# A change to a kernel

A Trainium2 kernel in raw Bass for eight cores. Each change is traced through the code before it is run; then its result is given, and at the end why.

## The inputs

The reference program's inputs, by name, type and shape, before any split over the cores:

~~~text
x: float32 [16, 128, 256]
ctx_512: float32 [16, 128, 64]
L0_xattn_Wc: float32 [256, 256]
L0_xattn_bc: float32 [256]
L0_ffn_gate_w: float32 [8, 256]
L0_ffn_w1: float32 [8, 256, 176]
L0_ffn_w3: float32 [8, 256, 176]
L0_ffn_w2: float32 [8, 176, 256]
L0_ffn_sw1: float32 [256, 352]
L0_ffn_sw3: float32 [256, 352]
L0_ffn_sw2: float32 [352, 256]
L1_ffn_router_w: float32 [256, 32]
L1_ffn_router_bias: float32 [32]
L1_ffn_w_gate: float32 [32, 256, 128]
L1_ffn_w_up: float32 [32, 256, 128]
L1_ffn_w_down: float32 [32, 128, 256]
L1_ffn_sw_gate: float32 [256, 256]
L1_ffn_sw_up: float32 [256, 256]
L1_ffn_sw_down: float32 [256, 256]
L2_xattn_Wq: float32 [256, 256]
L2_xattn_Wkv_expand: float32 [512, 64]
L2_xattn_Wout: float32 [256, 256]
L2_ffn_w_gate_up: float32 [2048, 256]
L2_ffn_w_proj: float32 [256, 1024]
L3_ffn_gate_w: float32 [8, 256]
L3_ffn_gate_bias: float32 [8]
L3_ffn_shared_gw: float32 [704, 256]
L3_ffn_shared_dw: float32 [256, 352]
L3_ffn_up_w: float32 [8, 352, 256]
L3_ffn_down_w: float32 [8, 256, 176]
~~~

## The kernel

This version passes the check below. Parts that the changes do not touch are left out, as marked.

~~~python
from collections import namedtuple
from contextlib import ExitStack
import numpy as np
import concourse.bass as bass
from concourse import mybir
from concourse.alu_op_type import AluOpType as ALU
F32 = mybir.dt.float32
F32R = mybir.dt.float32r
BF16 = mybir.dt.bfloat16
ACT = mybir.ActivationFunctionType
AX = mybir.AxisListType.X
CORES = 8
P = 128
NT = 2
T = NT * P
D = 256
KD = D // P
CD = 64
UNITS = 2 * NT
# ... lines 20 to 25 left out
STRIP = 32
class Attention:
    def __init__(self, name, index, d, ng, own_kv, src, to_x, stats, keys, step):
        self.name, self.index, self.d, self.ng, self.slot = name, index, d, ng, P // ng
# ... lines 30 to 35 left out
        self.unit, self.step = UNITS * index, step
ATT = {
    "A0": Attention("A0", 0, 16, 2, False, "x", False, 0, "A0", 0),
    "A1": Attention("A1", 1, 8, 4, False, "x", True, 2, "A1", 8),
    "A2": Attention("A2", 2, 16, 2, True, "q", False, None, "A2", 24),
    "A3": Attention("A3", 3, 8, 4, False, "x", True, 6, "A1", 32),
}
def order(ng):
    res = [("T", 0, 0), ("K", 3, 0), ("F", 0, 0), ("F", 0, 1), ("T", 1, 0), ("K", 1, 0)]
    res += [e for s in range(2, ng) for e in (("F", 0, s), ("K", 1, 0))] + [("F", 1, 0), ("R", 0, 0), ("K", 1, 0), ("F", 1, 1)]
    for n in range(UNITS):
        beside = [("F", 1, s) for s in range(2, ng)] + [("T", 2, 0)] if n == 0 else []
        beside += [("R", n + 1, 0)] if n + 1 < UNITS else []
        beside += [("F", n + 2, s) for s in range(ng)] + [("T", n + 3, 0)] if n + 2 < UNITS else []
        each = -(-len(beside) // ng)
        for s in range(ng):
            res += [("S", n, s)] + [e for e in beside[s * each:(s + 1) * each] if e[1] < UNITS]
# ... lines 53 to 56 left out
            if s == 1 and n:
                res.append(("O", n - 1, 0))
    return res + [("P", UNITS - 1, ng - 1), ("O", UNITS - 1, 0)]
# ... lines 60 to 65 left out
def with_quant(stages, chunks, start):
# ... lines 67 to 69 left out
    at = [start + round(j * (len(stages) - 1 - start) / n) for j in range(n)]
    res = []
    for i, e in enumerate(stages):
        res.append(e)
        for j in range(n):
            if at[j] == i:
# ... lines 76 to 78 left out
def with_second_product(stages):
    return [("T", 0, 0), ("W", 0, 0)] + stages[1:]
# ... lines 81 to 83 left out
N_TQ = (N_GU + 8 * D) // TQ_C
# ... lines 85 to 87 left out
TQ_F0, TQ_A1, TQ_F1 = 3, 0, 7
BEFORE_A2 = TQ_F0 + TQ_A1 + TQ_F1
ORDER = {"A0": with_others(order(2), [("H", i, 0) for i in range(SPLIT_IN_A0)] + [("L", 0, 0)], H_START, H_EVERY),
         "A1": with_others(with_quant(order(4), range(TQ_F0, TQ_F0 + TQ_A1), 4), [("H", i, 0) for i in F1_EARLY], 18, 12),
         "A2": with_quant(with_second_product(order(2)), range(BEFORE_A2, N_TQ), 0), "A3": with_others(order(4), [("H", i, 0) for i in F3_EARLY], 8, 12)}
TURNED = {a: [e[:2] for e in ORDER[a] if e[0] in ("T", "R", "O", "Qs")] for a in ORDER}
# ... lines 94 to 99 left out
NBQ = 8
W_UP, W_DOWN, W_C = KD * P, 2 * KD * P, 2 * KD * P + D
class Experts:
    def __init__(self, blocks, step, w, stats, route):
        self.n, self.step, self.w, self.stats, self.route = blocks, step, w, stats, route
F0 = Experts(NB8, 0, 0, 1, 0)
F1 = Experts(NB32, NB8, NB8, 3, 1)
F2 = Experts(NBQ, NB8 + NB32, None, 5, None)
F3 = Experts(NB8, NB8 + NB32 + NBQ, NB8 + NB32, 7, 2)
FFN = {"F0": F0, "F1": F1, "F2": F2, "F3": F3}
NW = 2 * NB8 + NB32
IDLE_START, IDLE_KEYS = 9, 3
# ... lines 112 to 118 stand in the diff
LAG = 2
AHEAD = RING - LAG - 1
HALF_E = 32
GRAIN = 16
TURN_AT = 4
EARLY = range(AHEAD, RING)
def blocks_of_step(n):
    between, after, downs = [], [], []
    spread, down = 2, 2
# ... lines 128 to 147 left out
def weighed(f):
    return f in (F0, F3)
LIN_N = {"gate0": 8, "router1": 32, "gate3": 8, "wc": 256, "wq": 256, "wkv": 512, "wout": 256}
LIN_K = {k: 1 if k == "wkv" else KD for k in LIN_N}
LIN_AT = {k: sum(LIN_N[j] * LIN_K[j] for j in list(LIN_N)[:i]) for i, k in enumerate(LIN_N)}
LW_C = sum(LIN_N[k] * LIN_K[k] for k in LIN_N)
ROUTER_C = LIN_AT["wc"]
TURNS = ["wc", "F0", "F1", "wq", "wout", "F2", "F3"]
TURN_LN = {"F0": 1, "F1": 3, "wq": 4, "F2": 5, "F3": 7}
PRODUCTS = ["wc", "F0", "F1", "wq", "wout", "F3"]
ROUTER = {"F0": "gate0", "F1": "router1", "F3": "gate3"}
FIRST_TILE_EARLY = ("F1", "F3")
# ... lines 160 to 163 left out
KEYS2_UNITS = range(KEYS2_AT + 4, KEYS2_AT + 4 + 3 * UNITS, 3)
SEMAPHORES = (
    "ld_x0 ld_x1 ld_c ld_b ld_lw st_out0 st_out1 const ident mask pad lwh lwl chain "
    "bn ag ve rs ep "
    "ln_xn ln_t ln_hi ln_lo ln_mm ln_out wcb "
    "re wgt wts wtt wtk sel sw "
    "kx kt k2 vu kv_t kv_hi kv_mm kv_out ku_hi ku ku_t k2own "
    "axn qh qhi qlo tq q1 f mx rq q2 st ex pv ot tb rd on o qpad "
    "w0 w1 w2 w3 d0 d1 d2 d3 d4 d5 d6 d7 whi wlo gate gu sil mul wb ah al dn y ones sq sg ss ms rms acc half xhalf "
# ... lines 173 to 179 stand in the diff
        eng.wait_ge(semaphore, value)
def build(nc, x, ctx, lw, bias_c, bias_r, bias_g, wb, qw, out):
    stack = ExitStack()
    with stack:
        def sb(name, shape, dt=F32, where=stack):
            return where.enter_context(nc.sbuf_tensor(name, shape, dt))
        X = sb("X", [P, NT, D])
        CTX = sb("CTX", [P, NT, CD])
        XN = sb("XN", [P, NT, D])
        AO = sb("AO", [P, NT, D])
        XT = sb("XT", [P, 2, KD, T], F32R)
        LW = sb("LW", [P, LW_C])
        RW = sb("RW", [P, 2, ROUTER_C], F32R)
        XW = sb("XW", [P, KD, T])
        CT = sb("CT", [CD, T])
# ... lines 195 to 197 left out
        WD = sb("WD", [P, RING, D])
        IDENT = sb("IDENT", [P, P])
# ... lines 200 to 206 left out
        BC = sb("BC", [P, D])
# ... lines 208 to 215 left out
        WTS = sb("WTS", [P, NT, P], F32R)
        WT = sb("WT", [P, T], F32R)
# ... lines 218 to 226 left out
        QX = sb("QX", [P, UNITS, BANK], F32R)
        KS1 = {"A1": sb("KS1_A1", [P, UNITS, 4 * P], F32R)}
        VU = {"A1": sb("VU_A1", [P, UNITS, 4, STRIP])}
        WQ = sb("WQ", [P, N_GU + NBQ * D], F32R)
        KU = sb("KU", [P, 2, BANK], F32R)
        KK = sb("KK", [P, NT, D])
        KX = KU[:, 0]
        with ExitStack() as first_keys:
            KS1["A0"] = sb("KS1_A0", [P, UNITS, 2 * P], F32R, first_keys)
            VU["A0"] = sb("VU_A0", [P, UNITS, 2, STRIP], F32, first_keys)
        KS2 = sb("KS2", [P, UNITS, 4, 2, P], F32R)
        VU["A2"] = sb("VU_A2", [P, UNITS, 8, STRIP])
# ... lines 239 to 243 left out
        SIL = sb("SIL", [P, 3, T])
        AV = sb("AV", [P, HELD, T])
        AH = sb("AH", [P, 3, T], F32R)
        AL = sb("AL", [P, 3, T], F32R)
        sb("UNUSED", [P, 10 * BANK - (9 + HELD) * T])
        QA = sb("QA", [P, 2, TQ_C])
        QU, QG, QS, QD, QM = (sb(f"Q{n}", [P, 2, TQ_C], BF16) for n in "UGSDM")
        SQ = sb("SQ", [P, 2, T])
        SQ_SUM = sb("SQ_SUM", [P, T])
        B = [stack.enter_context(nc.psum_tensor(f"B{i}", [P, BANK], F32)) for i in range(8)]
        S = Semaphores(*(stack.enter_context(nc.semaphore(n)) for n in SEMAPHORES))
        WSEM = (S.w0, S.w1, S.w2, S.w3)
        DSEM = (S.d0, S.d1, S.d2, S.d3, S.d4, S.d5, S.d6, S.d7)
        def step_of(idx):
            return idx if idx < F3.w else idx + NBQ
        def turn_at(name):
            return NT * TURNS.index(name)
        def turn_bank(name, t):
            return B[(6 if name in FFN else 0) + t]
        def low_at(name):
            return NT * [n for n in TURNS if n in FFN].index(name)
        def xn_at(name):
            return NT * list(TURN_LN).index(name)
        def mm_at(name):
            return sum(1 if p in FFN else NT for p in PRODUCTS[:PRODUCTS.index(name)])
        def out_at(name):
            return sum(NT for p in PRODUCTS[:PRODUCTS.index(name)] if p not in FFN)
        def routed_at(f, i):
            return max(0, i - 2) + (NB8 - 2 if f is F3 else 0)
        def low_done(idx):
            return S.wlo, idx + 1
        def tokens(t):
            return bass.ts(t, P)
# ... lines 277 to 279 left out
            return view.rearrange("p (g j d) -> p j g d", g=a.ng, j=4)
        def turned_before(a, k):
            stage, n = TURNED[a.name][k - 2]
            return {"T": S.q1, "R": S.q2, "O": S.o, "Qs": S.q_s}[stage], (0 if stage == "Qs" else a.unit) + n + 1
        def quant_stages(f, i):
            if f not in QUANT_AT:
                return []
            steps, first = QUANT_AT[f]
            return [(stage, first + steps.index(i - late)) for stage, late in QUANT_STEPS if i - late in steps]
        def router_bank(name):
# ... lines 290 to 295 stand in the diff
        @block.sync
        def _(sp):
            sp.dma_start(X[:, 0], x[0]).then_inc(S.ld_x0, 16)
            sp.dma_start(CTX[:], ctx.rearrange("b p d -> p b d")).then_inc(S.ld_c, 16)
            sp.dma_start(X[:, 1], x[1]).then_inc(S.ld_x1, 16)
            def weights(idx):
                if idx >= RAW:
                    sp.wait_ge(*low_done(idx - RAW))
                sp.dma_start(WS[:, idx % RAW], wb[idx][:, 0:W_DOWN]).then_inc(WSEM[idx % RAW], 16)
# ... lines 305 to 308 left out
            def quant_load(c):
                ge(sp, S.q_g, c - 1)
                sp.dma_start(QA[:, c % 2], qw[:, bass.ts(c, TQ_C)]).then_inc((S.ld_q0, S.ld_q1)[c % 2], 16)
            for idx in range(RAW):
                weights(idx)
            sp.dma_start(LW[:], lw).then_inc(S.ld_lw, 16)
# ... lines 315 to 317 left out
            for idx in range(RAW, NW):
# ... lines 319 to 326 left out
                for c in range(2, N_TQ):
                    before = c - 2
                    if before < TQ_F0:
                        after = QUANT_AT[F0][0][before] + 3 + AHEAD + RAW
                    elif before < TQ_F0 + TQ_A1:
                        after = F0.n - 1 + AHEAD + RAW
                    elif before < BEFORE_A2:
                        after = F1.w + QUANT_AT[F1][0][before - TQ_F0 - TQ_A1] + 3 + AHEAD + RAW
                    else:
                        after = F1.w + F1.n - 1 + AHEAD + RAW
# ... lines 337 to 346 left out
        def _(pool):
# ... lines 348 to 352 left out
            def identity():
                const(nc.gpsimd.memset(IDENT[:], 0.0))
                nc.gpsimd.affine_select(out=IDENT[:], in_=IDENT[:], compare_op=ALU.not_equal, fill=1.0, base=0,
                                        pattern=[[-1, P]], channel_multiplier=1).then_inc(S.ident, 1)
                const(nc.gpsimd.memset(HALF[:], -0.5))
            def causal_mask(n):
                held, of_query, of_key = ((KK, 1, -1), (AO, -1, 1))[n]
# ... lines 360 to 367 left out
            def zero_keys(name):
                nc.gpsimd.memset(KS1[name][:].bitcast(F32), 0.0).then_inc(S.pad, 1)
                const(nc.gpsimd.memset(VU[name][:], 0.0))
            def values(name):
                a = ATT[name]
                pool.wait_ge(S.ld_c, 16)
                of_ctx = CTX[:].rearrange("p b (u g d) -> p (b u) g d", u=2, g=a.ng)
                nc.gpsimd.memset(VU[name][:, :, :, a.d:a.d + 1], 1.0)
                nc.gpsimd.tensor_copy(VU[name][:, :, :, 0:a.d], of_ctx).then_inc(S.vu, 1)
            def own_values_zero():
                a = ATT["A2"]
                const(nc.gpsimd.memset(VU["A2"][:], 0.0))
                nc.gpsimd.memset(VU["A2"][:, :, :, a.d:a.d + 1], 1.0).then_inc(S.vu, 1)
            def own_keys_zero(n):
                done = nc.gpsimd.memset(KS2[:, n].bitcast(F32), 0.0)
                if n == UNITS - 1:
                    done.then_inc(S.pad, 1)
            def housekeeping(i):
                if i == HOUSE_AT:
                    pool.wait_ge(S.o, UNITS)
# ... lines 388 to 393 left out
                if 0 <= i - HOUSE_AT - 3 < UNITS:
                    own_keys_zero(i - HOUSE_AT - 3)
            def own_keys(n):
                a, b, u, k = ATT["A2"], n // 2, n % 2, n % 2
                src, dst = heads(KK[:, b, bass.ts(u, P)], a), slots(KU[:, k], a)
                if n == 0:
                    pool.wait_ge(S.kt, 2)
                    pool.wait_ge(S.kv_mm, NT)
                    nc.gpsimd.memset(KU[:].bitcast(F32), -1.0).then_inc(S.pad, 1)
                    pool.wait_ge(S.pad, 4)
                pool.wait_ge(S.kv_out, b + 1)
# ... lines 405 to 410 left out
            def query_pads(a):
                ge(pool, S.rq, a.unit)
                for n in range(UNITS):
                    last = nc.gpsimd.memset(slots(QX[:, n], a)[:, :, :, a.rows:].bitcast(F32), 0.0)
                last.then_inc(S.qpad, 1)
            def split_low(idx):
                pool.wait_ge(S.whi, idx + 1)
                for half in range(2):
                    cols = bass.ts(half, W_UP)
# ... lines 420 to 422 left out
            def routers_low():
                pool.wait_ge(S.lwh, 1)
                nc.gpsimd.tensor_tensor(RW[:, 1], LW[:, 0:ROUTER_C], RW[:, 0].bitcast(F32), ALU.subtract).then_inc(S.lwl, 1)
# ... lines 426 to 448 left out
            def beside_attention(a):
                for stage, n, _ in ORDER[a]:
# ... lines 451 to 455 left out
                    if (a, stage, n) == ("A1", "O", 1):
                        root(3, 0)
            def group_ones():
                nc.gpsimd.memset(GROUP[:], 0.0).then_inc(S.group, 1)
                for g in range(P // TQ_G):
                    pool.wait_ge(S.group, g + 1)
                    nc.gpsimd.memset(GROUP[bass.ts(g, TQ_G), bass.ts(g, TQ_G)], 1.0).then_inc(S.group, 1)
                pool.wait_ge(S.group, 1 + P // TQ_G)
            def experts(f):
                for i in range(f.n):
# ... lines 466 to 468 left out
                    if f is F0:
                        housekeeping(i)
                    if f is F1:
                        if i in KEYS2_UNITS:
                            own_keys(KEYS2_UNITS.index(i))
            identity()
            query_pads(ATT["A0"])
# ... lines 476 to 483 left out
            pool.wait_ge(S.qh, UNITS)
            for t in range(NT):
                nc.gpsimd.tensor_tensor(X[:, t], X[:, t], BC[:], ALU.add).then_inc(S.wcb, 1)
            zero_keys("A1")
            values("A1")
# ... lines 489 to 491 left out
            pool.wait_ge(S.ln_xn, xn_at("F0") + NT)
# ... lines 493 to 498 left out
            experts(F0)
            query_pads(ATT["A1"])
            for t in range(NT):
                root(2, t)
            beside_attention("A1")
            root(3, 1)
            experts(F1)
            query_pads(ATT["A2"])
            for t in range(NT):
                root(4, t)
            beside_attention("A2")
# ... lines 510 to 514 left out
            query_pads(ATT["A3"])
# ... lines 516 to 521 left out
            experts(F3)
        @block.scalar
        def _(act):
            def split_high(idx):
# ... lines 526 to 528 left out
                nc.scalar.copy(WH[:, idx % RING], WS[:, idx % RAW]).then_inc(S.whi, 1)
            def routers_high():
                act.wait_ge(S.ld_lw, 16)
                nc.scalar.copy(RW[:, 0], LW[:, 0:ROUTER_C]).then_inc(S.lwh, 1)
            def keys(name, bank):
                a = ATT[name]
                act.wait_ge(S.kt, key_index(name) + 1)
                act.wait_ge(S.pad, key_index(name) + 1)
                for g in range(a.ng):
                    row = slice(g * a.slot, g * a.slot + a.rows + 1)
                    last = nc.scalar.copy(KS1[name][row, :, bass.ts(g, P)],
                                          bank[row].rearrange("p (n k) -> p n k", n=UNITS))
# ... lines 541 to 547 left out
            def rounded_mask(n):
                act.wait_ge(S.mask, 2)
                nc.scalar.copy((MQ, MK)[n][:], (KK, AO)[n][:].rearrange("p t d -> p (t d)")).then_inc(S.mask, 1)
            def high(name, *tiles):
                for t in tiles or range(NT):
                    act.wait_ge(S.ln_t, turn_at(name) + t + 1)
                    nc.scalar.copy(XT[:, 0, :, tokens(t)] if name in FFN else XW[:, :, tokens(t)], turn_bank(name, t)[:, 0:D].rearrange("p (c q) -> p c q", c=KD)).then_inc(S.ln_hi, 1)
            def query_high(a, xbase, n):
                b, u = n // 2, n % 2
                if n == 0:
                    act.wait_ge(S.qpad, a.index + 1)
                if a.src == "x":
                    act.wait_ge(S.axn, xbase + n + 1)
                    src = XN[:, b, bass.ts(u, P)]
                else:
                    act.wait_ge(S.ln_out, out_at("wq") + b + 1)
                    src = AO[:, b, bass.ts(u, P)]
                nc.scalar.copy(slots(QX[:, n], a)[:, :, :, 2 * a.d:3 * a.d], heads(src, a)).then_inc(S.qhi, 1)
# ... lines 566 to 575 left out
            def attention(a, xbase=None):
                query_high(a, xbase, 0)
                if a.index == 0:
                    keys("A0", B[0])
                for stage, n, s in ORDER[a.name]:
                    u0, q0 = a.unit + n, a.step + n * a.ng
                    if stage == "T":
                        act.wait_ge(S.tq, u0 + 1)
                        if n >= 2:
                            act.wait_ge(S.f, q0 - a.ng)
                        nc.scalar.copy(QXT1[:, n % 2], B[4 + TURNED[a.name].index(("T", n)) % 2][:]).then_inc(S.q1, 1)
                        if n + 1 < UNITS:
                            query_high(a, xbase, n + 1)
                    if stage == "R":
                        act.wait_ge(S.rq, u0 + 1)
# ... lines 591 to 596 stand in the diff
                        nc.scalar.activation(EX[:, (q0 + s) % 4], B[2 + s % 2][:], ACT.Exp, scale=a.scale).then_inc(S.ex, 1)
                    if stage == "P" and s == a.ng - 1:
                        act.wait_ge(S.pv, q0 + a.ng)
                        if n >= 2:
                            act.wait_ge(S.tb, u0 - 1)
                        nc.scalar.copy(OT[:, n % 2, 0:a.ng * P], B[6 + n % 2][:, 0:a.ng * P]).then_inc(S.ot, 1)
                    quant(stage, n)
                    if stage == "H":
                        split_high(n)
                    if stage == "L":
                        routers_high()
            def exponentials(f):
                if f is F0:
                    act.wait_ge(S.re, 1)
                    nc.scalar.activation(R8[1][:], R8[0][:], ACT.Exp).then_inc(S.ep, 1)
                else:
                    act.wait_ge(S.ln_mm, mm_at("F1" if f is F1 else "F3") + 1)
# ... lines 614 to 631 stand in the diff
                    act.wait_ge(S.pad, 3)
                    a = ATT["A2"]
                    for g in range(a.ng):
                        row = slice(g * a.slot, (g + 1) * a.slot)
                        last = nc.scalar.copy(KS2[row, n, :, g], B[7][row].rearrange("p (j k) -> p j k", j=4))
                    last.then_inc(S.k2own, 1)
            def experts(f):
                def silu(i):
                    n = f.step + i
                    act.wait_ge(S.gate, n + 1)
                    ge(act, S.mul, n - 2)
                    nc.scalar.activation(SIL[:, n % 3], B[n % 2][:, 0:T], ACT.Silu).then_inc(S.sil, 1)
                def hidden_high(i):
# ... lines 645 to 649 left out
                    nc.scalar.copy(AH[:, n % 3], AV[:, n % HELD]).then_inc(S.ah, 1)
                def token_weights():
                    turned = 1 if f is F0 else 2
                    act.wait_ge(S.wtt, turned)
                    nc.scalar.copy(WT[:], B[4][:, 0:T]).then_inc(S.wtk, 1)
                for i in range(f.n):
                    silu(i)
                    if f is F0 and SPLIT_IN_WC + i < RING:
                        split_high(SPLIT_IN_WC + i)
                    if f is F2:
# ... lines 660 to 667 left out
                    if f is F0 and i == KEYS1_AT:
                        keys("A1", B[5])
                    if f is F0 and i in MASKS_AT:
                        rounded_mask(MASKS_AT.index(i))
                    for stage, c in quant_stages(f, i):
                        quant(stage, c)
                    if f is F1:
                        own_keys(i - KEYS2_AT)
                if f is F2:
                    hidden_high(f.n - 1)
            act.wait_ge(S.ident, 1)
            nc.scalar.copy(IDENTR[:], IDENT[:]).then_inc(S.ident, 1)
            attention(ATT["A0"], 0)
            high("wc")
            for idx in range(SPLIT_IN_A0, SPLIT_IN_WC):
                split_high(idx)
            high("F0")
            exponentials(F0)
# ... lines 686 to 692 stand in the diff
            first_exp(1)
            high("wq", 1)
            attention(ATT["A2"])
            first_silu()
            high("wout")
            high("F2")
            experts(F2)
            first_exp(2)
            attention(ATT["A3"], 2 * UNITS)
            high("F3")
            exponentials(F3)
            experts(F3)
        @block.vector
        def _(dve):
# ... lines 707 to 722 left out
            def keys(name):
                a, j = ATT[name], key_index(name)
                kx = KX.rearrange("p (c s) -> p c s", s=a.slot)
                of_ctx = CTX[:].rearrange("p b (c d) -> p (b c) d", d=a.d)
# ... lines 727 to 733 left out
            def turn(name):
                if name in TURN_LN and name not in FIRST_TILE_EARLY:
                    for t in range(NT):
                        normalise(TURN_LN[name], t, slice(0, D), S.ln_xn)
                for t in range(NT):
                    if name in FIRST_TILE_EARLY and t:
                        normalise(TURN_LN[name], t, slice(0, D), S.ln_xn)
                    low_part(name, t)
            def query_source(t):
                dve.wait_ge(S.ln_mm, mm_at("wq") + t + 1)
                nc.vector.tensor_copy(AO[:, t], B[2 + t][:, 0:D]).then_inc(S.ln_out, 1)
            def low_part(name, t):
                dve.wait_ge(S.ln_hi, turn_at(name) + t + 1)
                hi = XT[:, 0, :, tokens(t)]
                nc.vector.tensor_tensor(XT[:, 1, :, tokens(t)], turn_bank(name, t)[:, 0:D].rearrange("p (c q) -> p c q", c=KD),
                                        hi.bitcast(F32), ALU.subtract).then_inc(S.ln_lo, 1)
            def product(name, stats_of=None):
                for t in range(NT):
                    dve.wait_ge(S.ln_mm, mm_at(name) + t + 1)
                    got = B[2 + t][:, 0:D]
                    if name == "wc":
# ... lines 755 to 778 left out
            def route_of_8(f, part):
                r0, r1, r5 = R8[0][:], R8[1][:], R8[5][:]
                soft = f is F0
                if part == 0 and soft:
                    dve.wait_ge(S.ln_mm, mm_at("F0") + 1)
# ... lines 784 to 803 left out
            def weights_in_two(v, at, n):
                high, low = WTS[:, :, at:at + n], WTS[:, :, HALF_E + at:HALF_E + at + n]
                link(nc.vector.tensor_copy(high, v))
                nc.vector.tensor_tensor(low, v, high.bitcast(F32), ALU.subtract).then_inc(S.wgt, 1)
# ... lines 808 to 837 left out
            def queries(a, n):
                b, cols = n // 2, bass.ts(n % 2, P)
# ... lines 840 to 845 left out
                else:
                    src = heads(AO[:, b, cols], a)
                    dve.wait_ge(S.ln_out, out_at("wq") + b + 1)
                    nc.vector.tensor_copy(qx[:, :, :, 0:a.d], src).then_inc(S.qh, 1)
                dve.wait_ge(S.qh, a.unit + n + 1)
                nc.vector.tensor_tensor(qx[:, :, :, a.d:2 * a.d], src, qx[:, :, :, 0:a.d].bitcast(F32),
                                        ALU.subtract).then_inc(S.qlo, 1)
            def quant(stage, c, bank=None, by_dve=False):
# ... lines 854 to 871 left out
                if stage == "Qo":
                    dve.wait_ge(S.q_k, c + 1)
                    dve.wait_ge(S.q_g, c + 1)
                    nc.vector.tensor_tensor(WQ[:, bass.ts(c, TQ_C)], QM[:, k], QG[:, k], ALU.mult).then_inc(S.q_out, 1)
            def attention(a, to_stats=None, before=None):
                if not a.own_kv:
                    dve.wait_ge(S.qpad, a.index + 1)
# ... lines 879 to 882 left out
                on = a.index // 2 * UNITS
                for stage, n, s in ORDER[a.name]:
                    u0, q0 = a.unit + n, a.step + n * a.ng
# ... lines 886 to 894 left out
                    if stage == "O":
                        b, cols = n // 2, bass.ts(n % 2, P)
                        if a.to_x and n == 2:
                            dve.wait_ge(S.qhi, a.unit + 2)
                            normalise(to_stats, 0, slice(0, D), S.ln_xn)
                        dve.wait_ge(S.tb, u0 + 1)
                        bank = B[4 + TURNED[a.name].index(("O", n)) % 2]
# ... lines 902 to 916 left out
                    if stage == "Qs":
                        quant("Qs", n, B[4 + TURNED[a.name].index(("Qs", n)) % 2])
# ... lines 919 to 921 left out
            def experts(f, to_stats=None):
                def mul(i):
# ... lines 924 to 927 left out
                    nc.vector.tensor_tensor(AV[:, n % HELD], B[2 + n % 2][:, 0:T], SIL[:, n % 3], ALU.mult).then_inc(S.mul, 1)
                def weigh(i):
# ... lines 930 to 932 left out
                    nc.vector.tensor_tensor(AV[:, n % HELD], B[4][:, 0:T], AV[:, n % HELD], ALU.mult).then_inc(S.sw, 1)
# ... lines 934 to 942 left out
                def add(i):
# ... lines 944 to 948 left out
                    for t in range(NT):
                        got = B[4 + n % 2][:, bass.ts(t, D)]
# ... lines 951 to 956 left out
                def route(part):
                    if f is F1:
                        route_of_32(f, part)
                    elif f is not F2:
                        route_of_8(f, part)
                route(0)
                if f is not F2:
                    route(1)
                for i in range(f.n):
# ... lines 966 to 975 left out
                    if f is F2 and i >= 1:
                        low(i - 1)
                    if f is F2 and i >= 2:
                        gather(i - 1)
                    if f is F1:
# ... lines 981 to 984 left out
                    if f is F0 and i == KEYS1_AT - 1:
                        keys("A1")
                    for stage, c in quant_stages(f, i):
                        if stage in ("Qs", "Qd", "Qr", "Qo"):
                            quant(stage, c, B[5 if f is F0 else 6], True)
                if f is F2:
                    low(f.n - 1)
                if f is F1:
                    add(f.n - LAG - 1)
                    dve.wait_ge(S.y, f.n - LAG)
                    for t in range(NT):
                        for i in range(f.n - LAG, f.n):
                            dve.wait_ge(S.dn, f.step + i + 1)
                            last = nc.vector.scalar_tensor_tensor(out=X[:, t], in0=down_bank(i)[:, bass.ts(t, D)],
# ... lines 999 to 1002 left out
                        if t:
                            normalise(to_stats, 0, slice(0, D), S.ln_xn)
# ... lines 1005 to 1007 left out
                if f is F2:
# ... lines 1009 to 1013 left out
            def finish(f, t, to_stats):
                at = NT * (F0, F2, F3).index(f) + t
                if t:
                    dve.wait_ge(S.dn, f.step + f.n)
                else:
                    dve.wait_ge(S.half, at // NT + 1)
                if f is F2:
                    dve.wait_ge(S.rms, t + 1)
                    done = nc.vector.scalar_tensor_tensor(out=X[:, t], in0=B[6 + t][:, 0:D], scalar=RI[:, t:t + 1],
                                                          in1=X[:, t], op0=ALU.mult, op1=ALU.add)
                else:
                    done = nc.vector.tensor_tensor(X[:, t], B[6 + t][:, 0:D], X[:, t], ALU.add)
                done.then_inc(S.acc, 1)
                if to_stats:
                    dve.wait_ge(S.acc, at + 1)
# ... lines 1029 to 1036 left out
            attention(ATT["A0"])
            product("wc", 1)
            turn("F0")
            experts(F0, 2)
            attention(ATT["A1"], 3, F0)
            turn("F1")
            experts(F1, 4)
            normalise(TURN_LN["wq"], 1, slice(0, D), S.ln_xn)
            query_source(0)
            dve.wait_ge(S.qpad, ATT["A2"].index + 1)
            queries(ATT["A2"], 0)
            queries(ATT["A2"], 1)
            query_source(1)
            attention(ATT["A2"])
            product("wout", 5)
            turn("F2")
            experts(F2, 6)
            attention(ATT["A3"], 7, F2)
            turn("F3")
            experts(F3)
# ... lines 1057 to 1062 stand in the diff
            def keys(name, bank):
                j = key_index(name)
                pe.wait_ge(S.kx, j + 1)
                for n in range(UNITS):
                    last = nc.tensor.transpose(bank[:, tokens(n)], KX[:, tokens(n)].bitcast(F32), IDENT[:])
                last.then_inc(S.kt, 1)
            def turn(name, *tiles):
                for t in tiles or range(NT):
                    if name not in FIRST_TILE_EARLY and t == (name in ("wc", "wout")):
                        keep_clock(IDLE_TURN[name], B[1] if name in FFN or name == "wq" else B[3], IDENTR[:], KS1["A0" if name in ("wc", "F0") else "A1"][:, 0])
                    if name in TURN_LN:
                        pe.wait_ge(S.ln_xn, xn_at(name) + t + 1)
                        src = XN
                    else:
                        a = ATT["A0" if name == "wc" else "A2"]
                        pe.wait_ge(S.o, a.unit + 2 * t + 2)
                        src = AO
                    for c in range(KD):
# ... lines 1081 to 1086 stand in the diff
                        keep_clock(2, B[1], IDENTR[:], KS1["A0" if name == "F0" else "A1"][:, 0])
            def router(name, *tiles):
                n, at = LIN_N[ROUTER[name]], LIN_AT[ROUTER[name]]
                pe.wait_ge(S.lwl, 1)
                for t in tiles:
                    res = router_bank(name)[:, bass.ts(t, n)]
                    for part in range(2):
                        pe.wait_ge((S.ln_hi, S.ln_lo)[part], (turn_at, low_at)[part](name) + t + 1)
                        for c in range(KD):
                            x, w = XT[:, part, c, tokens(t)], bass.ds(at + c * n, n)
# ... lines 1097 to 1102 left out
            def product(name, *tiles):
                pe.wait_ge(S.ld_lw, 16)
                n = LIN_N[name]
                for t in tiles or range(NT):
                    pe.wait_ge(S.ln_hi, turn_at(name) + t + 1)
                    res = B[2 + t][:, 0:n]
                    for c in range(KD):
                        w = bass.ds(LIN_AT[name] + c * n, n)
                        last = nc.tensor.matmul(res, XW[:, c, tokens(t)], LW[:, w], start=c == 0, stop=c == KD - 1)
# ... lines 1112 to 1116 left out
            def attention(a):
                def turned(stage, n):
                    k = TURNED[a.name].index((stage, n))
# ... lines 1120 to 1122 left out
                def queries(stage, n, signal):
                    bank = turned(stage, n)
                    for j in range(4):
                        last = nc.tensor.transpose(bank[:, tokens(j)], QX[:, n, tokens(j)].bitcast(F32), IDENT[:])
                    last.then_inc(signal, 1)
                def for_maxima(n, s):
                    pe.wait_ge(S.q1, a.unit + n + 1)
# ... lines 1130 to 1133 left out
                    for i in range(jn):
                        j = s * jn + i
                        keys = KS2[:, n, j].rearrange("p g k -> p (g k)") if a.own_kv else KS1[a.keys][:, n]
                        last = nc.tensor.matmul(B[s % 2][:, bass.ts(i, w)], QXT1[:, n % 2, tokens(j)], keys,
                                                start=not a.own_kv, stop=True, skip_group_check=a.own_kv)
                    last.then_inc(S.f, 1)
                def scores(n, s):
                    q0 = a.step + n * a.ng
                    ge(pe, S.ex, q0 + s - 1)
                    if not a.own_kv:
                        last = nc.tensor.matmul(B[2 + s % 2][:], KS1[a.keys][:, n, tokens(s)], QXT2[:, n % 2], start=True, stop=True)
                    else:
                        nc.tensor.matmul(B[2 + s % 2][:], IDENTR[:], MK[:], start=True, stop=False, skip_group_check=True)
                        for j in range(4):
                            last = nc.tensor.matmul(B[2 + s % 2][:, tokens(j)], KS2[:, n, j, s], QXT2[:, n % 2, tokens(j)],
                                                    start=False, stop=True, skip_group_check=True)
                    last.then_inc(S.st, 1)
# ... lines 1151 to 1156 stand in the diff
                        values_of = VU[a.keys][:, n, 4 * s + j if a.own_kv else s]
                        last = nc.tensor.matmul(B[6 + n % 2][bass.ts(j, STRIP), tokens(s)], values_of, EX[:, (q0 + s) % 4, tokens(j)],
                                                start=True, stop=True, skip_group_check=True)
                    last.then_inc(S.pv, 1)
                pe.wait_ge(S.k2, a.keys == "A1" and 2 or 1)
                pe.wait_ge(S.vu, {"A0": 1, "A1": 2, "A2": 3}[a.keys])
                for stage, n, s in ORDER[a.name]:
                    if stage == "T":
                        pe.wait_ge(S.qlo, a.unit + n + 1)
                        pe.wait_ge(S.qhi, a.unit + n + 1)
                        queries("T", n, S.tq)
# ... lines 1168 to 1172 left out
                    elif stage == "S":
                        pe.wait_ge(S.q2, a.unit + n + 1)
# ... lines 1175 to 1181 left out
                    elif stage == "W":
                        product("wq", 1)
                    elif stage == "K":
                        keep_clock(n, B[6 if a.own_kv else 3], IDENTR[:], KS1["A1" if a.index else "A0"][:, 0])
                    elif stage == "O":
                        bank = turned("O", n)
                        if n == UNITS - 1:
                            keep_clock(IDLE_LAST, B[1], IDENTR[:], KS1["A1" if a.index else "A0"][:, 0])
                        pe.wait_ge(S.ot, a.unit + n + 1)
                        for g in range(a.ng):
# ... lines 1192 to 1206 stand in the diff
                    pe.wait_ge(S.kv_out, NT)
                    ge(pe, S.k2own, n)
                    for j in range(4):
                        last = nc.tensor.transpose(B[7][:, tokens(j)], KU[:, n % 2, tokens(j)].bitcast(F32), IDENT[:])
                    last.then_inc(S.ku_t, 1)
            def experts(name):
                f = FFN[name]
                def gate_up(i):
                    n = f.step + i
                    if f is F2:
                        pe.wait_ge(S.q_out, N_TQ)
                    else:
                        pe.wait_ge(*low_done(f.w + i))
                        k = (f.w + i) % RING
                    ge(pe, S.sil, n - 1)
                    if i == 0 and f is not F2:
                        router(name, *range(name in FIRST_TILE_EARLY, NT))
                    for bank, side, signal in ((B[n % 2], 0, S.gate), (B[2 + n % 2], 1, S.gu)):
                        if side == 1:
                            if weighed(f):
# ... lines 1227 to 1232 stand in the diff
                            if i == 0 and side == 0:
                                pe.wait_ge((S.ln_hi, S.ln_lo)[part], (turn_at, low_at)[part](name) + NT)
                            for c in range(KD):
                                x, first, final = XT[:, part, c], part == 0 and c == 0, part == 1 and c == KD - 1
                                if f is F2:
                                    w = WQ[:, bass.ts((2 * c + side) * NBQ + i, P)]
                                    last = nc.tensor.matmul(bank[:, 0:T], w, x, start=first, stop=final)
                                    continue
                                at = bass.ds(side * W_UP + c * P, P)
                                last = nc.tensor.matmul(bank[:, 0:T], WH[:, k, at], x, start=first, stop=final)
                                if part == 0:
                                    nc.tensor.matmul(bank[:, 0:T], WL[:, k, at], x, start=False, stop=False)
                        last.then_inc(signal, 1)
                def weights_turned():
                    pe.wait_ge(S.wgt, f.route + 1)
                    for t in range(NT):
                        last = nc.tensor.transpose(B[4][:, tokens(t)], WTS[:, t].bitcast(F32), IDENT[:])
                    last.then_inc(S.wtt, 1)
                def weights_to_units(i):
                    if i == 2:
                        pe.wait_ge(S.wtk, 1 if f is F0 else 2)
                        pe.wait_ge(S.sel, 1)
                    ge(pe, S.sw, routed_at(f, i))
                    nc.tensor.matmul(B[4][:, 0:T], SEL8[:, bass.ts(i, P)], WT[:], start=True, stop=True).then_inc(S.wb, 1)
                def down(i):
                    n = f.step + i
                    if f is F2:
                        pe.wait_ge(S.al, i + 1)
                        w = WQ[:, bass.ds(N_GU + i * D, D)]
                        for t in range(NT):
                            res = B[6 + t][:, 0:D]
                            nc.tensor.matmul(res, AH[:, n % 3, tokens(t)], w, start=i == 0, stop=False)
                            last = nc.tensor.matmul(res, AL[:, n % 3, tokens(t)], w, start=False, stop=i == f.n - 1)
                        last.then_inc(S.dn, 1)
                        return
                    if f is not F1 and i >= 2:
# ... lines 1269 to 1273 left out
                    if f is F1:
                        ge(pe, S.y, i - 1)
                    for t in range(NT):
                        hidden = AV[:, n % HELD, tokens(t)]
                        if f is F1:
                            last = nc.tensor.matmul(B[4 + n % 2][:, bass.ts(t, D)], hidden, WD[:, idx % RING], start=True, stop=True)
                        else:
                            last = nc.tensor.matmul(B[6 + t][:, 0:D], hidden, WD[:, idx % RING], start=i == 0, stop=i == f.n - 1)
                    last.then_inc(S.dn, 1)
                def squares():
                    pe.wait_ge(S.sg, f.n - 2)
                    for t in range(NT):
                        nc.tensor.matmul(B[4 + t][:, 0:2], SQ_SUM[:, tokens(t)], ONES[:], start=True, stop=False)
                    pe.wait_ge(S.sq, f.n)
                    for t in range(NT):
                        last = nc.tensor.matmul(B[4 + t][:, 0:2], SQ[:, (f.n - 1) % 2, tokens(t)], ONES[:], start=False, stop=True)
                    last.then_inc(S.ss, 1)
                def last_downs():
                    for t in range(NT):
                        for i in range(f.n - 1 - LAG, f.n):
                            n = f.step + i
                            if f is F2:
# ... lines 1296 to 1299 left out
                                w, res = WQ[:, bass.ds(N_GU + i * D, D)], B[6 + t][:, 0:D]
                                nc.tensor.matmul(res, AH[:, n % 3, tokens(t)], w, start=False, stop=False)
                                last = nc.tensor.matmul(res, AL[:, n % 3, tokens(t)], w, start=False, stop=i == f.n - 1)
                            else:
# ... lines 1304 to 1307 left out
                                last = nc.tensor.matmul(B[6 + t][:, 0:D], AV[:, n % HELD, tokens(t)], WD[:, idx % RING],
# ... lines 1309 to 1313 left out
                if f is F2:
                    keep_clock(2, B[1], IDENTR[:], KS1["A1"][:, 0])
                behind = LAG + 1 if f is F2 else LAG
                for i in range(f.n + behind):
# ... lines 1318 to 1322 left out
                    if weighed(f) and i >= f.n - 1 or f is F2 and i >= f.n:
                        if i == (f.n - 1 if weighed(f) else f.n):
                            last_downs()
                    elif f is not F2:
# ... lines 1327 to 1332 left out
                    if f is F0 and i == KEYS1_AT:
                        ge(pe, S.q_s, sum(1 for j in QUANT_AT[F0][0] if j + 1 < KEYS1_AT))
                        keys("A1", B[5])
                    for stage, c in quant_stages(f, i):
                        if stage == "Qs":
                            if f is F0 and i >= KEYS1_AT:
                                pe.wait_ge(S.k2, 2)
                            elif f is F0:
                                pe.wait_ge(S.re, 1)
                            else:
                                pe.wait_ge(S.kv_out, NT)
                            ge(pe, S.q_s, c)
                            quant(c, B[5 if f is F0 else 6])
                    if f is F1:
                        own_keys(i - KEYS2_AT)
            pe.wait_ge(S.ones, 1)
            of_ones = XT[:, 0].rearrange("p c t -> p (c t)")
# ... lines 1350 to 1355 stand in the diff
            product("wc")
            turn("F0")
            experts("F0")
            keep_clock(IDLE_ATT["A1"], B[1], IDENTR[:], KS1["A1"][:, 0])
            attention(ATT["A1"])
            turn("F1")
            experts("F1")
            turn("wq", 0)
            keep_clock(IDLE_WQ, B[6], IDENTR[:], KS1["A1"][:, 0])
            product("wq", 0)
            turn("wq", 1)
            keep_clock(IDLE_WQ, B[6], IDENTR[:], KS1["A1"][:, 0])
            pe.wait_ge(S.mask, 4)
            attention(ATT["A2"])
            turn("wout")
            product("wout")
            turn("F2")
            experts("F2")
            keep_clock(IDLE_ATT["A3"], B[1], IDENTR[:], KS1["A1"][:, 0])
            attention(ATT["A3"])
            turn("F3")
            experts("F3")
def _tiles(w):
    return w.reshape(-1, P, w.shape[1]).transpose(1, 0, 2)
def _blocks(gate, up, down):
    n = -(-gate.shape[1] // P)
    res = np.zeros((n, P, W_C), np.float32)
    def padded(w):
        full = np.zeros((n * P, D), np.float32)
        full[:w.shape[0]] = w
        return full
    for at, w in ((0, gate), (W_UP, up)):
        sides = padded(w.T).reshape(n, P, KD, P)
        res[:, :, at:at + KD * P] = sides.transpose(0, 3, 2, 1).reshape(n, P, KD * P)
    res[:, :, W_DOWN:] = padded(down).reshape(n, P, D)
    return res
def _wide(w):
    return w.transpose(1, 0, 2).reshape(D, -1)
def layout(i):
    lin = {"gate0": i["L0_ffn_gate_w"].T, "wc": i["L0_xattn_Wc"].T, "router1": i["L1_ffn_router_w"],
           "wq": i["L2_xattn_Wq"].T, "wkv": i["L2_xattn_Wkv_expand"].T, "wout": i["L2_xattn_Wout"].T,
           "gate3": i["L3_ffn_gate_w"].T}
    lw = np.zeros((P, LW_C), np.float32)
    for k, w in lin.items():
        c, n = LIN_AT[k], LIN_N[k] * LIN_K[k]
        if k == "wkv":
            lw[0:CD, c:c + n] = w
# ... lines 1403 to 1405 left out
    w0 = _blocks(cat([i["L0_ffn_sw1"], _wide(i["L0_ffn_w1"])], 1), cat([i["L0_ffn_sw3"], _wide(i["L0_ffn_w3"])], 1),
                 cat([i["L0_ffn_sw2"], i["L0_ffn_w2"].reshape(-1, D)]))
    w1 = _blocks(cat([i["L1_ffn_sw_gate"], _wide(i["L1_ffn_w_gate"])], 1), cat([i["L1_ffn_sw_up"], _wide(i["L1_ffn_w_up"])], 1),
                 cat([i["L1_ffn_sw_down"], i["L1_ffn_w_down"].reshape(-1, D)]))
    e3, s3 = i["L3_ffn_up_w"].transpose(0, 2, 1), i["L3_ffn_shared_gw"].T
    w3 = _blocks(cat([s3[:, SHARED:], _wide(e3[:, :, 0:EI])], 1), cat([s3[:, 0:SHARED], _wide(e3[:, :, EI:])], 1),
                 cat([i["L3_ffn_shared_dw"].T, i["L3_ffn_down_w"].transpose(0, 2, 1).reshape(-1, D)]))
    qw = cat([_tiles(i["L2_ffn_w_gate_up"].T).reshape(P, -1), _tiles(i["L2_ffn_w_proj"].T).reshape(P, -1)], 1)
    return {"lw": lw, "bias_c": i["L0_xattn_bc"], "bias_r": i["L1_ffn_router_bias"], "bias_g": i["L3_ffn_gate_bias"],
            "wb": cat([w0, w1, w3]), "qw": qw}
def kernel(**inputs):
# ... lines 1417 to 1424 left out
    out = nc.dram_tensor("out", (NT, P, D), F32, kind="ExternalOutput").ap()
# ... lines 1426 to 1428 left out
~~~

## The check

Each version is built for the chip and then run in the instruction-level simulator with its race detector on. The run must end, and the outputs must be finite and agree with the reference within bounds. A version can fail by a data race, a semaphore race, a deadlock, NaN or inf, wrong values, a read of memory that it has not written, or a refusal by the build. The simulator fills memory that was never written with NaN and refuses most reads of bytes that still belong to an earlier tile.

## Change 1, to the kernel above

~~~diff
--- before.py
+++ after.py
@@ -112,7 +112,7 @@
 IDLE_ATT = {"A1": 8, "A3": 16}
 IDLE_LAST = 3
 IDLE_WQ = 4
-IDLE_TURN = {"wc": 2, "F0": 13, "F1": 9, "wq": 8, "wout": 2, "F2": 13, "F3": 9}
+IDLE_TURN = {"wc": 2, "F0": 13, "F1": 1, "wq": 8, "wout": 2, "F2": 13, "F3": 9}
 RAW, RING = 4, 8
 HELD = 6
 DOWN_BEHIND = 3
@@ -173,7 +173,7 @@
     "ld_q0 ld_q1 group q_a q_g q_sum q_s q_d q_m q_r q_k q_out"
 ).split()
 Semaphores = namedtuple("Semaphores", SEMAPHORES)
-QUANT_AT = {F0: (range(3, 3 + 3 * TQ_F0, 3), 0), F1: ((7, 11, 14, 17, 20, 23, 26), TQ_F0 + TQ_A1)}
+QUANT_AT = {F0: (range(3, 3 + 3 * TQ_F0, 3), 0), F1: ((5, 8, 12, 15, 19, 22, 26), TQ_F0 + TQ_A1)}
 QUANT_STEPS = (("Qa", 0), ("Qg", 1), ("Qs", 1), ("Qd", 2), ("Qr", 3), ("Qo", 4))
 def ge(eng, semaphore, value):
     if value > 0:
@@ -290,6 +290,8 @@
             return B[3 if name in FIRST_TILE_EARLY else 5]
         def down_bank(i):
             return B[4 + i % 2]
+        def own_bank(t):
+            return B[4 + (TURNED["A1"].index(("O", UNITS - 1)) + 1) % 2 if t else 2]
         def key_index(name):
             return {"A0": 0, "A1": 1}[name]
         block = stack.enter_context(nc.Block())
@@ -591,6 +593,9 @@
                         if n >= 2:
                             act.wait_ge(S.st, q0 - a.ng)
                         nc.scalar.copy(QXT2[:, n % 2], B[4 + TURNED[a.name].index(("R", n)) % 2][:]).then_inc(S.q2, 1)
+                        if a.index == 0 and n == 0:
+                            act.wait_ge(S.kv_t, 1)
+                            nc.scalar.copy(CT[:], B[7][0:CD, 0:T]).then_inc(S.kv_hi, 1)
                     if stage == "S":
                         act.wait_ge(S.st, q0 + s + 1)
                         ge(act, S.pv, q0 + s - 3)
@@ -614,18 +619,15 @@
                     n = 32 if f is F1 else 8
                     of_all = router_bank("F1" if f is F1 else "F3")[:, 0:NT * n].rearrange("p (t n) -> p t n", t=NT)
                     nc.scalar.activation((RT if f is F1 else R8)[0][:], of_all, ACT.Exp, scale=-1.0).then_inc(S.ep, 1)
+            def own_values():
+                a = ATT["A2"]
+                act.wait_ge(S.vu, 3)
+                for t in range(NT):
+                    act.wait_ge(S.kv_mm, t + 1)
+                    of_v = own_bank(t)[:, D:].rearrange("p (u h d) -> p u h d", u=2, d=a.d)
+                    nc.scalar.copy(VU["A2"][:, 2 * t:2 * t + 2, :, 0:a.d], of_v)
+                    nc.scalar.copy(KK[:, t], own_bank(t)[:, 0:D]).then_inc(S.kv_out, 1)
             def own_keys(at):
-                if at == 0:
-                    act.wait_ge(S.kv_t, 1)
-                    nc.scalar.copy(CT[:], B[6][0:CD, 0:T]).then_inc(S.kv_hi, 1)
-                if at == 3:
-                    a = ATT["A2"]
-                    act.wait_ge(S.vu, 3)
-                    for t in range(NT):
-                        act.wait_ge(S.kv_mm, t + 1)
-                        of_v = B[6 + t][:, D:].rearrange("p (u h d) -> p u h d", u=2, d=a.d)
-                        nc.scalar.copy(VU["A2"][:, 2 * t:2 * t + 2, :, 0:a.d], of_v)
-                        nc.scalar.copy(KK[:, t], B[6 + t][:, 0:D]).then_inc(S.kv_out, 1)
                 if at + KEYS2_AT - 4 in KEYS2_UNITS:
                     n = KEYS2_UNITS.index(at + KEYS2_AT - 4)
                     act.wait_ge(S.ku_t, n + 1)
@@ -686,7 +688,9 @@
             experts(F0)
             first_exp(0)
             attention(ATT["A1"], UNITS)
-            high("F1")
+            high("F1", 0)
+            own_values()
+            high("F1", 1)
             exponentials(F1)
             experts(F1)
             high("wq", 0)
@@ -1057,6 +1061,13 @@
             finish(F3, 1, None)
         @block.tensor
         def _(pe):
+            def own_products():
+                pe.wait_ge(S.kv_hi, 1)
+                w = bass.ds(LIN_AT["wkv"], LIN_N["wkv"])
+                for t in range(NT):
+                    if t:
+                        pe.wait_ge(S.o, ATT["A1"].unit + UNITS - 1)
+                    nc.tensor.matmul(own_bank(t)[:], CT[:, tokens(t)], LW[0:CD, w], start=True, stop=True).then_inc(S.kv_mm, 1)
             def keep_clock(n, bank, by, of):
                 for _ in range(n):
                     nc.tensor.matmul(bank[:, 0:of.shape[1]], by, of, start=True, stop=True)
@@ -1081,6 +1092,8 @@
                         last = nc.tensor.transpose(turn_bank(name, t)[:, tokens(c)], src[:, t, tokens(c)], IDENT[:])
                     last.then_inc(S.ln_t, 1)
                     if t == 0 and name in FIRST_TILE_EARLY:
+                        if name == "F1":
+                            own_products()
                         keep_clock(IDLE_TURN[name], B[1], IDENTR[:], KS1["A1"][:, 0])
                         router(name, 0)
                     elif name in FFN and (t == 0 or name == "F2"):
@@ -1151,6 +1164,8 @@
                 def values(n, s):
                     q0 = a.step + n * a.ng
                     pe.wait_ge(S.ex, q0 + s + 1)
+                    if a.index == 0 and n == 1 and s == 0:
+                        pe.wait_ge(S.kv_hi, 1)
                     if s == 0 and n >= 2:
                         pe.wait_ge(S.ot, a.unit + n - 1)
                     for j in range(4):
@@ -1192,15 +1207,6 @@
                             last = nc.tensor.transpose(bank[:, tokens(g)], OT[:, n % 2, tokens(g)], IDENT[:])
                         last.then_inc(S.tb, 1)
             def own_keys(at):
-                if at == 0:
-                    for t in range(NT):
-                        last = nc.tensor.transpose(B[6][0:CD, tokens(t)], CTX[:, t], IDENT[:])
-                    last.then_inc(S.kv_t, 1)
-                if at == 2:
-                    pe.wait_ge(S.kv_hi, 1)
-                    w = bass.ds(LIN_AT["wkv"], LIN_N["wkv"])
-                    for t in range(NT):
-                        nc.tensor.matmul(B[6 + t][:], CT[:, tokens(t)], LW[0:CD, w], start=True, stop=True).then_inc(S.kv_mm, 1)
                 if at + KEYS2_AT - 3 in KEYS2_UNITS:
                     n = KEYS2_UNITS.index(at + KEYS2_AT - 3)
                     pe.wait_ge(S.ku, n + 1)
@@ -1227,6 +1233,8 @@
                                 for b in BETWEEN[i]:
                                     weights_to_units(b)
                             ge(pe, S.mul, n - 1)
+                            if i == 0 and f is F1:
+                                pe.wait_ge(S.kv_out, NT)
                             if i == 1 and name in FIRST_TILE_EARLY:
                                 pe.wait_ge(S.ep, f.route + 1)
                         for part in range(2):
@@ -1350,6 +1358,9 @@
             keep_clock(IDLE_START, B[1], XT[:, 0, 0, 0:P], of_ones)
             pe.wait_ge(S.ident, 2)
             keys("A0", B[0])
+            for t in range(NT):
+                last = nc.tensor.transpose(B[7][0:CD, tokens(t)], CTX[:, t], IDENT[:])
+            last.then_inc(S.kv_t, 1)
             keep_clock(IDLE_KEYS, B[1], XT[:, 0, 0, 0:P], of_ones)
             attention(ATT["A0"])
             turn("wc")
~~~

### Trace

1. Hunks in order.
- `IDLE_TURN["F1"]` goes from 9 to 1: fewer dummy matmuls in B[1].
- `QUANT_AT[F1]` becomes (5, 8, 12, 15, 19, 22, 26), still seven entries.
- `own_bank(t)` is new: a PSUM bank.
- ACT, A0 stage R, n=0: wait `kv_t`, copy B[7] to CT, increment `kv_hi`.
- ACT `own_values` is new: waits `vu` 3 and `kv_mm`, writes VU["A2"] and KK, increments `kv_out`. The `at == 0` and `at == 3` blocks leave `own_keys`.
- ACT `high("F1")` is split around `own_values()`.
- PE `own_products` is new: CT times LW into `own_bank`, `kv_mm`; called in `turn("F1")` after tile 0.
- PE `values`: wait `kv_hi` at A0, n=1, s=0.
- PE `own_keys` loses its `at == 0` and `at == 2` blocks.
- PE `gate_up`: wait `kv_out` at F1, i=0, side 1.
- PE start: transposes of CTX into B[7], `kv_t`.

2. Which banks does `own_bank` give? The expression parses as `(4 + (...) % 2) if t else 2`. So t=0 is B[2]. For t=1, TURNED["A1"] holds T, R and O four times each; TQ_A1 is 0, so there is no Qs. That is 12 entries. `order` places R 3 among the stages beside n=2, O 2 during n=3, and O 3 last. So O 2 is index 10 (B[4]) and O 3 is index 11 (B[5]). `(11+1) % 2` is 0, so t=1 is B[4]. Each output is [128, 512] fp32, one full bank, which the Trainium skill's PSUM page allows for one matmul.

3. Early transposes: is CTX loaded when PE reads it? PE has just run `keys("A0", B[0])`, which waits `kx` 1. DVE's `keys` builds KX from `of_ctx`, so its increment follows its own use of CTX. DVE's wait for `ld_c` is in lines left out; the printed chain is kx, then transpose. IDENT is covered by `pe.wait_ge(S.ident, 2)`. Output `B[7][0:CD, tokens(t)]` is [64, 128] from CTX[:, t], [128, 64], the removed call's shapes.

4. Does anyone overwrite B[7] before ACT copies it? In A0, T/R/O use B[4] and B[5], maxima B[0] and B[1], scores B[2] and B[3], stage K B[3], values B[6 + n%2]. The first B[7] write is `values(1, 0)`, which now waits `kv_hi` 1. ACT's copy waits `kv_t` 1 and comes in R 0, while PE cannot yet be writing B[7]. No collision.

5. Can that pair deadlock? ACT at R 0 waits for `kv_t`, which PE increments before `attention(ATT["A0"])` begins. PE at values(1, 0) waits for ACT's R 0, and R 0 precedes S 0 in `order`. ACT needs `rq` for R 0, which does not depend on values of n=1. Closed. CT has no other printed writer, and it lies outside `first_keys`.

6. `own_products`, t=0, into B[2]. The last users are A1's scores s=0 and 2 of n=3, read by ACT's Exp. Before reaching `turn("F1")` PE ran values(3, 3), which waits `ex` at q0+4, so every Exp of A1 has read its bank. LW: PE passed `ld_lw` 16 in `product("wc")`. CT: `kv_hi` 1.

7. t=1 into B[4]. The wait is `S.o >= ATT["A1"].unit + UNITS - 1` = 4 + 3 = 7. A0 gives 4 increments, and A1's O 0, 1 and 2 bring it to 7. Index 10 (O 2) is the last user of B[4], and `turned_before` for k=12 would name ("O", 2), S.o, 4+2+1 = 7: the same value. DVE may still be reading B[5] for O 3, a different bank. The body of stage O is partly left out, but this is the release the kernel's own bank rule uses.

8. Who next writes B[2] and B[4]? Router F1 is in B[3], keep_clock in B[1], `turn` tile 1 in B[7]. The up product at i=0 uses B[2 + n%2]. The new line `pe.wait_ge(S.kv_out, NT)` stands under side 1, before it. If n is odd, B[2] comes at i=1, later still. B[4] is next written by F1's `down`, which starts LAG=2 trips later, behind the same wait. B[0] for the gate is not involved.

9. Cycle at the turn? PE: tile 0 transposes, `ln_t`, own product 0, wait o=7, own product 1, keep_clock, router(0), waiting `ln_hi` and `ln_lo` of tile 0. ACT: `high("F1", 0)` first (`(0,)` is truthy, so only tile 0), then `own_values`, then `high("F1", 1)`. DVE: tile 0's low part needs only ACT's first piece; then it normalises tile 1 and does its low part after ACT's second. O 2 on DVE needs `tb` of n=2, already issued by PE. PE's tile 1 needs `ln_xn`, from DVE, which does not wait for `kv_out`. Every wait points back to earlier work.

10. `own_values` waits `vu` 3, the count from `own_values_zero`. Its call is not printed; housekeeping in F0 has lines left out. Pool's printed work before F1 (query_pads, roots, beside A1) waits on nothing that ACT produces after `own_values`, so even a call at F1's start ends the wait. VU then gets ACT's columns 0:d over zeros and ones, ordered by that wait.

11. KK: it held a mask, written by Pool and read by ACT in `rounded_mask` during F0 behind `mask` 2. ACT's later write comes behind its wait for `kv_mm`, which PE raises after it waited for `ex` of A1, ACT increments later than `rounded_mask`; and Pool's writing is ordered by the mask wait. Pool reads KK in `own_keys` after `kv_out` b+1. ACT reads B[2] and B[4] after `kv_mm` t+1, an ordinary fp32 PSUM source.

12. Removed block: what did it protect? B[6] and B[7] no longer hold own values. F1's Qs writes B[6] from i=6. Before that, gate side 0 at i=0 waits `ln_hi` and `ln_lo` for both tiles, so both readers of the turn's banks are finished. B[7] takes `KU` transposes behind `kv_out` and `k2own`, later still. Pool's KU memset still waits `kt` 2, and `kv_mm` 2 now arrives earlier. KX's last reader is the PE transpose counted by `kt`, so nothing is lost.

13. New quant steps. Gaps are 3, 4, 3, 4, 3, 4; the old minimum was also 3. Steps lead by at most 4, so the last Qo is at 26+4=30, unchanged. F0's run, at 3, 6, 9, ends at 13. First trip: c=3 has Qa at 5, Qg and Qs at 6, Qd 7, Qr 8, Qo 9, and c=4's Qa falls at 8. Middle: c=6 at 15. Loads: c=3 and 4 follow F0 steps. c=5 follows `F1.w + 5 + 3 + AHEAD + RAW`, and its `ge(sp, S.q_g, 4)` needs c=3's Qg at step 6. The offset shifts with the step, so SP does not run ahead of what feeds that Qg. c=5's Qa is at 12. PE's `kv_out` wait is now already met.

14. Do own keys and quant block each other at a shared step? Pool makes unit n at u, PE turns it at u+3, ACT copies at u+4. With spacing 3, PE's `ge(k2own, n)` needs the copy from two steps earlier. Quant adds only waits on the same or earlier steps. It remains acyclic.

15. Weighing: no fault was found. The riskiest access is the matmul into B[4] while A1's last output is being drained; the `S.o` wait for 7 closes it. On the reading side, the `kv_out` wait before the up product closes B[2]. The residual risk lies in left-out quant and stage-O lines. The forecast is that the version should pass.

Verdict before the run: it passes the check (chance of passing: 86 in 100).

### Result

The version passed the check. It also gave the right result on a Trainium2 chip.

## Why change 1 passed

A near version failed with a data race:

~~~text
PsumBankConflict: PSUM bank conflict (core 0): PE WRITE(B4) and the earlier DVE READ(B4) both use PSUM bank 4, partitions 0-31, and nothing orders them: the earlier instruction is DVE instruction #164 and engine PE is only synchronized with DVE instructions through #162.
Prior Instruction I-1907 : DVE TensorTensor wait:S[rd]>=7 out=[dt.float32@ON_set:[[256, 128], [1, 128]]] in=[dt.float32@B4_set:[[512, 128], [32, 16], [1, 8]], dt.float32@RD_set:[[32, 128], [1, 16], [0, 8]]] op=AluOpType.mult  update:S[on]++1
[cut]
~~~

From that version to this one:

~~~diff
--- before.py
+++ after.py
@@ -1066,4 +1066,6 @@
                 w = bass.ds(LIN_AT["wkv"], LIN_N["wkv"])
                 for t in range(NT):
+                    if t:
+                        pe.wait_ge(S.o, ATT["A1"].unit + UNITS - 1)
                     nc.tensor.matmul(own_bank(t)[:], CT[:, tokens(t)], LW[0:CD, w], start=True, stop=True).then_inc(S.kv_mm, 1)
             def keep_clock(n, bank, by, of):
~~~

The tightest place is the second own product, `own_bank(1)`, which is B[4]. `TURNED["A1"]` has twelve entries: O 2 is index 10 (B[4]) and O 3 is index 11 (B[5]). PE reaches `own_products` right after the tile 0 transposes of `turn("F1")`. Those waited only for `ln_xn`, and DVE issues that `normalise` in stage O at `n == 2` before it waits for `tb` and reads the bank. So PE can arrive while DVE still reads O 2 from B[4].

The message shows exactly this. DVE #164 waits `S[rd]>=7` (4 from A0 plus the third of A1, hence likely O 2) and multiplies out of B4, while PE is synchronized only through #162, likely that `normalise`. The added `pe.wait_ge(S.o, ATT["A1"].unit + UNITS - 1)` waits for 4 + 3 = 7, the value `turned_before` gives for the next user of that bank.

The rule is the message's: two engines on one PSUM bank and the same partitions need an order. The Trainium skill's PSUM page says the same per bank and quadrant. Tile 0 needs no such wait: B[2] is free because `values` waited `ex` for every Exp. Afterwards the `kv_out` wait before the first up product guards both banks. The near version's behaviour on a chip was not run.

The trace in hindsight. The forecast was right. Step 7 decided it: it found the last user of B[4] to be O 2 and the wait of 7 to be the matching release; step 2 supplied the bank. The near version's message confirms the reader, and the repaired version's pass confirms the wait. No step's conclusion is found false, but step 15's "A1's last output" is loose: the output at risk is O 2, the last one in B[4], and A1's last output, O 3, is in B[5]. Steps 3, 7 and 10 rested partly on left-out lines: DVE's wait for `ld_c`, the body of stage O, and the call of `own_values_zero`. Step 13's spacing of the quant steps also leans on left-out load lines. The pass shows that these doubts did no harm in the simulator, and the separate chip run gave the right result.

To carry over. When a product is moved forward into a PSUM bank that another engine drains, find that bank's last reader and check that the writer waits on a semaphore raised after that read. Here `ln_xn` came from DVE too, but from an instruction issued before it.
